# A change to a kernel

A Trainium2 kernel in raw Bass for eight cores. Each change is traced through the code before it is run; then its result is given, and at the end why.

## The inputs

From the reference program:

~~~python
kernel_name = 'mk_prb_d1_jaxref_r8_5e906a'
~~~

The reference program's inputs, by name, type and shape, before any split over the cores:

~~~text
L0_attn_x: float32 [2, 1024, 512]
L0_attn_Wq: float32 [512, 16, 32]
L0_attn_bq: float32 [16, 32]
L0_attn_Wk: float32 [512, 16, 8]
L0_attn_bk: float32 [16, 8]
L0_attn_Wv: float32 [512, 16, 8]
L0_attn_bv: float32 [16, 8]
L0_ffn_w1: float32 [1792, 512]
L0_ffn_w1_scale: float32 [14, 4]
L0_ffn_w3: float32 [1792, 512]
L0_ffn_w3_scale: float32 [14, 4]
L0_ffn_w2: float32 [512, 1792]
L0_ffn_w2_scale: float32 [4, 14]
~~~

## The kernel

This version passes the check below. Lines that stand in the diff are not repeated here, as marked.

~~~python
from contextlib import ExitStack
import concourse.bass as bass
from concourse import mybir
F32 = mybir.dt.float32
BF16 = mybir.dt.bfloat16
F32R = mybir.dt.float32r
ALU = mybir.AluOpType
ACT = mybir.ActivationFunctionType
AX = mybir.AxisListType
# ... lines 10 to 48 stand in the diff
        def sb(name, shape, dt=F32):
            return ctx.enter_context(nc.sbuf_tensor(name, shape, dt))
        def ps(name, shape):
            return ctx.enter_context(nc.psum_tensor(name, shape, F32))
        def sem(name):
            return ctx.enter_context(nc.semaphore(name))
        acc = sb("acc", [P, TILES, E])
        xn = sb("xn", [P, TILES, E])
        xT_hi = sb("xT_hi", [P, KB, T], F32R)
        xT_lo = sb("xT_lo", [P, KB, T], F32R)
        w_raw = sb("w_raw", [P, NBLK, MATS, E])
        gu_hi = sb("gu_hi", [P, GU_RING, 2, E], F32R)
        gu_lo = sb("gu_lo", [P, GU_RING, 2, E], F32R)
        dn_hi = sb("dn_hi", [P, DN_RING, E], F32R)
        dn_lo = sb("dn_lo", [P, DN_RING, E], F32R)
# ... lines 64 to 88 stand in the diff
        guess = sb("guess", [P, TILES])
        rstd = sb("rstd", [P, TILES])
        newton = sb("newton", [P, TILES])
        eps = sb("eps", [P, 1])
        warm = sb("warm", [P, 2])
        products = wq_raw[:].rearrange("p kb n -> p (kb n)")
        ps_g = ps("ps_g", [P, 2, BANK])
        ps_u = ps("ps_u", [P, 2, BANK])
        ps_y = ps("ps_y", [P, TILES, BANK])
# ... lines 98 to 119 stand in the diff
        def by_kb(w):
# ... lines 121 to 126 stand in the diff
                sp.dma_start(w_raw[:, n, GATE:UP + 1], w_all[n, :, GATE:UP + 1]).then_inc(gu_in[n], 16)
# ... lines 128 to 154 stand in the diff
            load_down(NBLK - 1)
            for i, (t, cols) in enumerate(OUT_PIECES):
                sp.wait_ge(acc_done, i + 1)
                sp.dma_start(out_tiles[t][:, cols], acc[:, t, cols]).then_inc(stored, 16)
# ... lines 159 to 181 stand in the diff
                parts = [(kb, a, w) for a, w in ((xT_hi, wq_hi), (xT_lo, wq_hi), (xT_hi, wq_lo)) for kb in range(KB)]
                pe.wait_ge(wq_hi_done, 1)
# ... lines 184 to 191 stand in the diff
                    if n >= 2:
                        pe.wait_ge(freed, n - 1)
                    pe.wait_ge(gu_hi_done, gu_count(n, m))
                    parts = [(kb, w, xt) for w, xt in ((gu_hi, xT_hi), (gu_hi, xT_lo), (gu_lo, xT_hi))
                             for kb in range(KB)]
                    for i, (kb, w, xt) in enumerate(parts):
                        if i == 2 * KB:
                            pe.wait_ge(gu_lo_done, gu_count(n, m))
# ... lines 200 to 250 stand in the diff
            def gate_up_hi(n):
                act.wait_ge(gu_scaled, gu_count(n, UP))
                if n >= GU_RING:
                    act.wait_ge(u_done, n - GU_RING + 1)
                nc.scalar.copy(gu_hi[:, n % GU_RING], w_raw[:, n, GATE:UP + 1]).then_inc(gu_hi_done, 1)
            def down_scale(n):
                act.wait_ge(dn_in[n], 16)
                for j in range(KB):
                    w = w_raw[:, n, DOWN, j * P:(j + 1) * P]
                    s = DOWN * KB + j
                    last = nc.scalar.mul(w, w, scale[:, n, s:s + 1])
                last.then_inc(dn_scaled_act, 1)
            def down_hi(n):
                if n in DN_SCALED_BY_ACT:
                    act.wait_ge(dn_scaled_act, upto(DN_SCALED_BY_ACT, n))
                else:
                    act.wait_ge(dn_scaled_dve, n + 1)
                if n >= DN_RING:
                    act.wait_ge(y_done, n - DN_RING + 1)
                nc.scalar.copy(dn_hi[:, n % DN_RING], w_raw[:, n, DOWN]).then_inc(dn_hi_done, 1)
            def move_queries():
                act.wait_ge(q_done, TILES)
                nc.scalar.copy(query[:], ps_y[:, :, 0:DH]).then_inc(q_moved, 1)
            def silu(n):
                act.wait_ge(g_done, n + 1)
                if n >= H_RING:
                    act.wait_ge(prod_done, n - H_RING + 1)
                nc.scalar.activation(gate[:, n % H_RING], ps_g[:, n % 2, 0:T], ACT.Silu).then_inc(silu_done, 1)
            def hidden_hi(n):
                act.wait_ge(prod_done, n + 1)
                if n >= H_RING:
                    act.wait_ge(y_done, n - H_RING + 1)
                nc.scalar.copy(h_hi[:, n % H_RING], ps_u[:, n % 2, 0:T]).then_inc(hhi_done, 1)
            act.wait_ge(eps_set, 1)
# ... lines 285 to 307 stand in the diff
                    act.wait_ge(exp_ready, 1)
                    nc.scalar.activation(scores[:], scores[:], ACT.Exp, scale=float(D) ** -0.5).then_inc(exp_done, 1)
# ... lines 310 to 316 stand in the diff
                for later in DN_SCALE_AT.get(n, []):
                    down_scale(later)
        @block.gpsimd
        def _(pool):
            def gate_up_lo(n):
                pool.wait_ge(gu_hi_done, gu_count(n, UP))
                nc.gpsimd.tensor_tensor(gu_lo[:, n % GU_RING], w_raw[:, n, GATE:UP + 1],
                                        gu_hi[:, n % GU_RING].bitcast(F32), ALU.subtract).then_inc(gu_lo_done, 1)
            def down_lo(n):
                pool.wait_ge(dn_hi_done, n + 1)
                nc.gpsimd.tensor_tensor(dn_lo[:, n % DN_RING], w_raw[:, n, DOWN], dn_hi[:, n % DN_RING].bitcast(F32),
# ... lines 328 to 336 stand in the diff
                    pool.wait_ge(gu_hi_done, gu_count(n, m))
                    nc.gpsimd.tensor_tensor(gu_lo[:, n, m], w_raw[:, n, m], gu_hi[:, n, m].bitcast(F32), ALU.subtract
                                            ).then_inc(gu_lo_done, 1)
            for n in range(NBLK):
                for later in SPLIT_AT.get(n, [])[:1]:
                    gate_up_lo(later)
                for later in DN_SPLIT_AT.get(n, []):
                    down_lo(later)
                for later in SPLIT_AT.get(n, [])[1:]:
                    gate_up_lo(later)
        @block.vector
        def _(dve):
            def layernorm_step(what, t):
# ... lines 350 to 361 stand in the diff
                    step = nc.vector.tensor_scalar(half_var[:, one], mean_var[:, t, 1:2], EPS, -0.5, ALU.add, ALU.mult)
                elif what == "guess":
                    dve.wait_ge(sqrt_done, t + 1)
# ... lines 365 to 376 stand in the diff
                nc.vector.tensor_scalar(xn[:, t], acc[:, t], mean_var[:, t, 0:1], rstd[:, t:t + 1],
                                        ALU.subtract, ALU.mult).then_inc(xn_done, 1)
# ... lines 379 to 385 stand in the diff
                    dve.wait_ge(gu_in[n], 16)
                if n == 0 and m == GATE:
                    dve.wait_ge(scale_copied, 1)
                w = by_kb(w_raw[:, n, m])
                nc.vector.tensor_tensor(w, w, scale_operand(scale_ps[:, n], m * KB, KB), ALU.mult
                                        ).then_inc(gu_scaled, 1)
            def scale_gate_up(n):
                dve.wait_ge(gu_in[n], 16)
                w = w_raw[:, n, GATE:UP + 1].rearrange("p m (kb n) -> p (m kb) n", kb=KB)
                nc.vector.tensor_tensor(w, w, scale_operand(scale_ps[:, n], 0, 2 * KB), ALU.mult).then_inc(gu_scaled, 1)
            def scale_down(n):
                dve.wait_ge(dn_in[n], 16)
                w = by_kb(w_raw[:, n, DOWN])
                nc.vector.tensor_tensor(w, w, scale_operand(scale_ps[:, n], DOWN * KB, KB), ALU.mult
                                        ).then_inc(dn_scaled_dve, 1)
            def hidden_product(n):
                dve.wait_ge(silu_done, n + 1)
                dve.wait_ge(u_done, n + 1)
                up = ps_u[:, n % 2, 0:T]
                nc.vector.tensor_tensor(up, gate[:, n % H_RING], up, ALU.mult).then_inc(prod_done, 1)
            def hidden_lo(n):
                dve.wait_ge(hhi_done, n + 1)
                if n >= H_RING:
                    dve.wait_ge(y_done, n - H_RING + 1)
                nc.vector.tensor_tensor(h_lo[:, n % H_RING], ps_u[:, n % 2, 0:T], h_hi[:, n % H_RING].bitcast(F32),
                                        ALU.subtract).then_inc(hlo_done, 1)
            def sum_query_weights():
                dve.wait_ge(wq_in, 16)
                nc.vector.tensor_reduce(wq_sum[:], wq_raw[:].rearrange("p kb (n r) -> p kb n r", r=REP), AX.X,
                                        ALU.add).then_inc(wq_summed, 1)
# ... lines 416 to 425 stand in the diff
                ins.then_inc(att_ops, 1)
            def att_wait():
# ... lines 428 to 445 stand in the diff
                                               k.unsqueeze(1).broadcast_to([P, D, D, HKV]), ALU.mult))
            def score_sums(t):
                att_wait()
                att_op(nc.vector.tensor_reduce(scores[:, t], deh, AX.X, ALU.add))
            def subtract_top():
                att_wait()
                att_op(nc.vector.tensor_reduce(top[:], scores[:], AX.X, ALU.max))
                att_wait()
                nc.vector.tensor_tensor(scores[:], scores[:], top[:].unsqueeze(3).broadcast_to([P, TILES, D, D]),
                                        ALU.subtract).then_inc(exp_ready, 1)
            def softmax_total():
                dve.wait_ge(exp_done, 1)
                att_op(nc.vector.tensor_reduce(total[:], scores[:], AX.X, ALU.add))
                att_wait()
                att_op(nc.vector.reciprocal(total[:], total[:]))
            def value_products(t):
                att_wait()
                v = ps_kv[:, t, DH:2 * DH].rearrange("p (e h) -> p h e", e=D)
                att_op(nc.vector.tensor_tensor(dhe, scores[:, t].unsqueeze(2).broadcast_to([P, D, HKV, D]),
                                               v.unsqueeze(1).broadcast_to([P, D, HKV, D]), ALU.mult))
            def value_sums(t):
                att_wait()
                att_op(nc.vector.tensor_reduce(att_out[:, t].rearrange("p (d h) -> p d h", d=D), dhe, AX.X, ALU.add))
            def add_attention():
                att_wait()
                o = att_out[:].rearrange("p t (d h) -> p t d h", d=D)
                att_op(nc.vector.tensor_tensor(o, o, total[:].unsqueeze(3).broadcast_to([P, TILES, D, HKV]), ALU.mult))
                att_wait()
                a = acc[:].rearrange("p t (n r) -> p t n r", r=REP)
# ... lines 475 to 483 stand in the diff
                6: [subtract_top],
                7: [softmax_total],
                8: [lambda: value_products(0)],
# ... lines 487 to 520 stand in the diff
           L0_ffn_w1, L0_ffn_w1_scale, L0_ffn_w3, L0_ffn_w3_scale, L0_ffn_w2, L0_ffn_w2_scale):
    import numpy as np
    import concourse.bacc as bacc
    from concourse.bass_utils import run_bass_kernel_spmd
# ... lines 525 to 530 stand in the diff
    inter, dim = w1.shape
# ... lines 532 to 541 stand in the diff
    nc = bacc.Bacc("TRN2", target_bir_lowering=False, num_devices=1)
    args = [nc.dram_tensor(name, a.shape, mybir.dt.from_np(a.dtype), kind="ExternalInput").ap()
            for name, a in in_maps[0].items()]
    out = nc.dram_tensor("out", x_parts[0].shape, F32, kind="ExternalOutput").ap()
    fused_block(nc, *args, out)
    result = run_bass_kernel_spmd(nc, in_maps, core_ids=list(range(CORES)))
    return np.stack([r["out"] for r in result.results]).reshape(x.shape)
~~~

## The check

Each version is built for the chip and then run in the instruction-level simulator with its race detector on. The run must end, and the outputs must be finite and agree with the reference within bounds. A version can fail by a data race, a semaphore race, a deadlock, NaN or inf, wrong values, a read of memory that it has not written, or a refusal by the build. The simulator fills memory that was never written with NaN and refuses most reads of bytes that still belong to an earlier tile.

## Change 1, to the kernel above

~~~diff
--- before.py
+++ after.py
@@ -10,39 +10,39 @@
 CORES = 8
 P = 128
 EPS = 1e-5
-WARM_UP = 10
+WARM_UP = 6
 GATE, UP, DOWN = 0, 1, 2
-def fused_block(nc: bass.Bass, x, wq, bq, wk, bk, wv, bv, w_all, scales, identity, out):
+def fused_block(nc: bass.Bass, x, rows, wq, wkv_all, w_all, out):
     T, E = x.shape
-    D, HKV = wk.shape[1], wk.shape[2]
-    H = wq.shape[2]
-    REP = H // HKV
+    NBLK, _, MATS, _ = w_all.shape
     KB = E // P
-    NBLK, _, MATS, _ = w_all.shape
     TILES = T // P
-    DH = D * HKV
+    DH = wkv_all.shape[3]
+    REP = wq.shape[2] // DH
+    HKV = 8
+    D = DH // HKV
     SCALES = MATS * KB
     BANK = 512
-    GU_RING, DN_RING, H_RING, DOWN_LAG = 4, 4, 3, 2
+    GU_RING, DN_RING, H_RING = 4, 4, 3
     LAST = NBLK - 1
+    BY_MATRIX = 3
     assert TILES == 2 and T <= BANK and DH == P and DH * REP == E == BANK and TILES * 2 * DH <= BANK
-    assert NBLK * SCALES <= BANK and NBLK > 8
+    assert NBLK * SCALES <= BANK and NBLK > 8 and rows.shape == (REP, 3 * DH + NBLK * SCALES)
+    SCALE_AT = {1: [3, 4], 2: [5, 6]} | {n: [n + 4] for n in range(3, NBLK - 4)}
+    SPLIT_AT = {1: [3], 2: [4, 5]} | {n: [n + 3] for n in range(3, NBLK - 3)}
+    DN_SCALE_AT = {2: [2], 3: [3, 4], 4: [5, 6]} | {n: [n + 2] for n in range(5, NBLK - 2)}
+    DN_SPLIT_AT = {1: [0], 2: [1], 3: [2], 4: [3, 4], 5: [5, 6]} | {n: [n + 1] for n in range(6, NBLK - 1)}
     DN_SCALED_BY_ACT = range(2, NBLK)
-    SCALE_AT = {0: [3], 1: [4, 5]} | {n: [n + 4] for n in range(2, NBLK - 4)}
-    SPLIT_AT = {1: [3, 4]} | {n: [n + 3] for n in range(2, NBLK - 3)}
-    DN_SCALE_AT = {1: [2], 2: [3], 3: [4], 4: [5, 6]} | {n: [n + 2] for n in range(5, NBLK - 2)}
-    DN_SPLIT_AT = {n: [n] for n in range(5)} | {5: [5, 6]} | {n: [n + 1] for n in range(6, NBLK - 1)}
+    DOWN_AT = {3: [0, 1]} | {n: [n - 2] for n in range(4, NBLK)}
     EXP_STEP = 7
-    LN_STEPS = [("stats 0", 0), ("stats 1", 0), ("moments", 0), ("stats 0", 1), ("half_var", 0), ("guess", 0),
-                ("newton", 0), ("stats 1", 1), ("rstd", 0), ("moments", 1), ("half_var", 1), ("guess", 1),
-                ("newton", 1), ("rstd", 1)]
-    HALVES = (slice(0, E // 2), slice(E // 2, E))
-    OUT_PIECES = [(0, slice(0, E)), (1, slice(0, 3 * E // 4)), (1, slice(3 * E // 4, E))]
+    LN_STEPS = [("stats", 0), ("moments", 0), ("half_var", 0), ("stats", 1), ("guess", 0), ("newton", 0), ("rstd", 0),
+                ("moments", 1), ("half_var", 1), ("guess", 1), ("newton", 1), ("rstd", 1)]
+    OUT_PIECES = [(0, slice(0, E)), (1, slice(0, E // 2)), (1, slice(E // 2, E))]
+    ROW_BQ, ROW_BKV, ROW_SCALES = slice(0, DH), slice(DH, 3 * DH), slice(3 * DH, 3 * DH + NBLK * SCALES)
     x_tiles = x.rearrange("(t p) e -> t p e", p=P)
     out_tiles = out.rearrange("(t p) e -> t p e", p=P)
     def upto(blocks, n):
         return sum(b <= n for b in blocks)
-    BY_MATRIX = 3
     def gu_count(n, m):
         return 2 * n + m + 1 if n < BY_MATRIX else BY_MATRIX + n + 1
     with ExitStack() as ctx:
@@ -64,25 +64,24 @@
         gate = sb("gate", [P, H_RING, T])
         h_hi = sb("h_hi", [P, H_RING, T], F32R)
         h_lo = sb("h_lo", [P, H_RING, T], F32R)
-        wq_raw = sb("wq_raw", [P, KB, D * H])
+        wq_raw = sb("wq_raw", [P, KB, DH * REP])
         wq_sum = sb("wq_sum", [P, KB, DH])
-        wkv = sb("wkv", [P, 2, KB, DH])
+        wkv = sb("wkv", [P, KB, 2, DH])
         wq_hi = sb("wq_hi", [P, KB, DH], F32R)
         wq_lo = sb("wq_lo", [P, KB, DH], F32R)
         wkv_hi = sb("wkv_hi", [P, KB, 2, DH], F32R)
         wkv_lo = sb("wkv_lo", [P, KB, 2, DH], F32R)
-        bq_raw = sb("bq_raw", [P, D * H])
-        bq_sum = sb("bq_sum", [P, DH])
-        bkv = sb("bkv", [P, 2 * DH])
+        row = sb("row", [REP, 3 * DH + NBLK * SCALES])
         scale = sb("scale", [P, NBLK, SCALES])
         warm_up = sb("warm_up", [P, BANK], BF16)
         ident = sb("ident", [P, P])
+        ones = sb("ones", [P, P])
         query = sb("query", [P, TILES, DH])
         scores = sb("scores", [P, TILES, D, D])
         top = sb("top", [P, TILES, D])
         total = sb("total", [P, TILES, D])
         att_out = sb("att_out", [P, TILES, DH])
-        stats = sb("stats", [P, TILES, 2, 6])
+        stats = sb("stats", [P, TILES, 6])
         mean_var = sb("mean_var", [P, TILES, 2])
         half_var = sb("half_var", [P, TILES])
         std = sb("std", [P, TILES])
@@ -98,22 +97,22 @@
         ps_kv = ps("ps_kv", [P, TILES, 2 * DH])
         ps_scale = ps("ps_scale", [P, BANK])
         scale_ps = ps_scale[:, 0:NBLK * SCALES].rearrange("p (n s) -> p n s", n=NBLK)
-        x_in = [[sem(f"x_in{t}_{half}") for half in range(2)] for t in range(TILES)]
+        x_in = [sem(f"x_in{t}") for t in range(TILES)]
         gu_in = [sem(f"gu_in{n}") for n in range(NBLK)]
         dn_in = [sem(f"dn_in{n}") for n in range(NBLK)]
-        wkv_in = [sem(s) for s in ("wk_in", "wv_in")]
-        scale_in, ident_in, wq_in, bias_in, stored = (
-            sem(s) for s in ("scale_in", "ident_in", "wq_in", "bias_in", "stored"))
-        warm_up_set, eps_set, ln_ops, sqrt_done, xn_done, t_done, xhi_done, xlo_done = (
-            sem(s) for s in ("warm_up_set", "eps_set", "ln_ops", "sqrt_done", "xn_done", "t_done", "xhi_done", "xlo_done"))
-        scale_copied = sem("scale_copied")
+        rows_in, wkv_in, wq_in, stored = (sem(s) for s in ("rows_in", "wkv_in", "wq_in", "stored"))
+        warm_up_set, eps_set, ones_set, ident_set, ln_ops, sqrt_done, xn_done, t_done, xhi_done, xlo_done = (
+            sem(s) for s in ("warm_up_set", "eps_set", "ones_set", "ident_set", "ln_ops", "sqrt_done", "xn_done", "t_done",
+                             "xhi_done", "xlo_done"))
+        scale_spread, scale_copied = (sem(s) for s in ("scale_spread", "scale_copied"))
         gu_scaled, gu_hi_done, gu_lo_done = (sem(s) for s in ("gu_scaled", "gu_hi_done", "gu_lo_done"))
         dn_scaled_dve, dn_scaled_act, dn_hi_done, dn_lo_done = (
             sem(s) for s in ("dn_scaled_dve", "dn_scaled_act", "dn_hi_done", "dn_lo_done"))
-        wkv_hi_done, wkv_lo_done, wq_summed, wq_hi_done, wq_lo_done, bq_summed = (
-            sem(s) for s in ("wkv_hi_done", "wkv_lo_done", "wq_summed", "wq_hi_done", "wq_lo_done", "bq_summed"))
-        g_done, u_done, silu_done, prod_done, hhi_done, hlo_done, y_done, acc_done = (
-            sem(s) for s in ("g_done", "u_done", "silu_done", "prod_done", "hhi_done", "hlo_done", "y_done", "acc_done"))
+        wkv_hi_done, wkv_lo_done, wq_summed, wq_hi_done, wq_lo_done = (
+            sem(s) for s in ("wkv_hi_done", "wkv_lo_done", "wq_summed", "wq_hi_done", "wq_lo_done"))
+        g_done, u_done, silu_done, prod_done, hhi_done, hlo_done, y_done, tile_done, acc_done = (
+            sem(s) for s in ("g_done", "u_done", "silu_done", "prod_done", "hhi_done", "hlo_done", "y_done", "tile_done",
+                             "acc_done"))
         kv_done, q_done, q_moved, att_ops, exp_ready, exp_done = (
             sem(s) for s in ("kv_done", "q_done", "q_moved", "att_ops", "exp_ready", "exp_done"))
         block = ctx.enter_context(nc.Block())
@@ -121,6 +120,7 @@
             return w.rearrange("p (kb n) -> p kb n", kb=KB)
         def scale_operand(scales_of_block, first, count):
             return scales_of_block[:, first:first + count].unsqueeze(2).broadcast_to([P, count, P])
+        KB_HALVES = (slice(0, KB // 2), slice(KB // 2, KB))
         @block.sync
         def _(sp):
             def load_gate_up(n):
@@ -128,27 +128,14 @@
             def load_down(n):
                 sp.dma_start(w_raw[:, n, DOWN], w_all[n, :, DOWN]).then_inc(dn_in[n], 16)
             for t in range(TILES):
-                for half, cols in enumerate(HALVES):
-                    sp.dma_start(acc[:, t, cols], x_tiles[t][:, cols]).then_inc(x_in[t][half], 16)
-            for m, w in enumerate((wk, wv)):
-                sp.dma_start(wkv[:, m], w.rearrange("(kb p) d h -> p kb (d h)", p=P)).then_inc(wkv_in[m], 16)
-            sp.dma_start(ident[:], identity).then_inc(ident_in, 16)
-            sp.dma_start(scale[:], scales.rearrange("(o n) s -> o n s", o=1).broadcast_to([P, NBLK, SCALES])
-                         ).then_inc(scale_in, 16)
-            load_gate_up(0)
-            load_gate_up(1)
-            sp.dma_start(wq_raw[:], wq.rearrange("(kb p) d h -> p kb (d h)", p=P)).then_inc(wq_in, 16)
-            load_gate_up(2)
+                sp.dma_start(acc[:, t], x_tiles[t]).then_inc(x_in[t], 16)
+            sp.dma_start(row[:], rows).then_inc(rows_in, 16)
+            sp.dma_start(wkv[:], wkv_all).then_inc(wkv_in, 16)
+            for n in range(3):
+                load_gate_up(n)
+            sp.dma_start(wq_raw[:], wq).then_inc(wq_in, 16)
             load_down(0)
-            sp.dma_start(bq_raw[:], bq.rearrange("(o d) h -> o (d h)", o=1).broadcast_to([P, D * H])
-                         ).then_inc(bias_in, 16)
-            sp.dma_start(bkv[:, 0:DH], bk.rearrange("(o d) h -> o (d h)", o=1).broadcast_to([P, DH])
-                         ).then_inc(bias_in, 16)
-            sp.dma_start(bkv[:, DH:], bv.rearrange("(o d) h -> o (d h)", o=1).broadcast_to([P, DH])
-                         ).then_inc(bias_in, 16)
-            load_gate_up(3)
-            load_down(1)
-            for n in range(4, NBLK):
+            for n in range(3, NBLK):
                 load_gate_up(n)
                 load_down(n - 2)
             load_down(NBLK - 2)
@@ -159,23 +146,45 @@
             sp.wait_ge(stored, 16 * len(OUT_PIECES))
         @block.tensor
         def _(pe):
+            def warm(count):
+                for _i in range(count):
+                    pe.matmul(ps_g[:, 0, :], warm_up[:, 0:P], warm_up[:], start=True, stop=True)
             def transpose_tile(t):
                 pe.wait_ge(xn_done, t + 1)
                 for kb in range(KB):
-                    last = pe.transpose(ps_y[:, t, kb * P:(kb + 1) * P], xn[:, t, kb * P:(kb + 1) * P], ident[:])
+                    last = pe.transpose(ps_u[:, t, kb * P:(kb + 1) * P], xn[:, t, kb * P:(kb + 1) * P], ident[:])
                 last.then_inc(t_done, 1)
-            def keys_values(t):
+            def key_value_bias():
+                pe.wait_ge(rows_in, 16)
+                pe.wait_ge(ones_set, 1)
+                pe.matmul(ps_kv[:], ones[0:REP, :], row[:, ROW_BKV].unsqueeze(1).broadcast_to([REP, TILES, 2 * DH]),
+                          start=True, stop=False)
+            def spread_scales():
+                pe.matmul(ps_scale[:, 0:NBLK * SCALES], ones[0:REP, :], row[:, ROW_SCALES], start=True, stop=True
+                          ).then_inc(scale_spread, 1)
+            def query_bias():
+                for t in range(TILES):
+                    pe.matmul(ps_y[:, t, 0:DH], ones[0:REP, :], row[:, ROW_BQ], start=True, stop=False)
+            def keys_values_hi(t):
                 cols = slice(t * P, (t + 1) * P)
-                parts = [(kb, a, w) for a, w in ((xT_hi, wkv_hi), (xT_lo, wkv_hi), (xT_hi, wkv_lo)) for kb in range(KB)]
                 pe.wait_ge(xhi_done, t + 1)
-                pe.wait_ge(wkv_hi_done, 2)
-                for i, (kb, a, w) in enumerate(parts):
-                    if i == KB:
-                        pe.wait_ge(xlo_done, t + 1)
-                    if i == 2 * KB:
-                        pe.wait_ge(wkv_lo_done, 2)
-                    last = pe.matmul(ps_kv[:, t, :], a[:, kb, cols], w[:, kb].rearrange("p m n -> p (m n)"),
-                                     start=(i == 0), stop=(i == len(parts) - 1))
+                for kb in range(KB):
+                    if t == 0 and kb % 2 == 0:
+                        pe.wait_ge(wkv_hi_done, kb // 2 + 1)
+                    pe.matmul(ps_kv[:, t, :], xT_hi[:, kb, cols], wkv_hi[:, kb].rearrange("p m n -> p (m n)"),
+                              start=False, stop=False)
+                pe.wait_ge(xlo_done, t + 1)
+                for kb in range(KB):
+                    pe.matmul(ps_kv[:, t, :], xT_lo[:, kb, cols], wkv_hi[:, kb].rearrange("p m n -> p (m n)"),
+                              start=False, stop=False)
+            def keys_values_lo():
+                for half, kbs in enumerate(KB_HALVES):
+                    pe.wait_ge(wkv_lo_done, half + 1)
+                    for t in range(TILES):
+                        for kb in range(kbs.start, kbs.stop):
+                            last = pe.matmul(ps_kv[:, t, :], xT_hi[:, kb, t * P:(t + 1) * P],
+                                             wkv_lo[:, kb].rearrange("p m n -> p (m n)"), start=False,
+                                             stop=kb == KB - 1 and t == TILES - 1)
                 last.then_inc(kv_done, 1)
             def queries(t):
                 cols = slice(t * P, (t + 1) * P)
@@ -184,8 +193,8 @@
                 for i, (kb, a, w) in enumerate(parts):
                     if i == 2 * KB:
                         pe.wait_ge(wq_lo_done, 1)
-                    last = pe.matmul(ps_y[:, t, 0:DH], a[:, kb, cols], w[:, kb, :],
-                                     start=(i == 0), stop=(i == len(parts) - 1))
+                    last = pe.matmul(ps_y[:, t, 0:DH], a[:, kb, cols], w[:, kb, :], start=False,
+                                     stop=(i == len(parts) - 1))
                 last.then_inc(q_done, 1)
             def gate_up(n):
                 for m, ps_m, done, freed in ((GATE, ps_g, g_done, silu_done), (UP, ps_u, u_done, hlo_done)):
@@ -200,51 +209,67 @@
                         last = pe.matmul(ps_m[:, n % 2, 0:T], w[:, n % GU_RING, m, kb * P:(kb + 1) * P], xt[:, kb, :],
                                          start=(i == 0), stop=(i == len(parts) - 1))
                     last.then_inc(done, 1)
+            def down_parts(n):
+                hi, lo = h_hi[:, n % H_RING], h_lo[:, n % H_RING]
+                w_hi, w_lo = dn_hi[:, n % DN_RING], dn_lo[:, n % DN_RING]
+                return [(hi, w_hi), (hi, w_lo), (lo, w_hi)]
+            def down_tile(n, t, first=False, final=False):
+                for i, (h, w) in enumerate(down_parts(n)):
+                    last = pe.matmul(ps_y[:, t, :], h[:, t * P:(t + 1) * P], w, start=first and i == 0,
+                                     stop=final and i == 2)
+                return last
+            def wait_down(n):
+                pe.wait_ge(dn_lo_done, n + 1)
+                pe.wait_ge(hlo_done, n + 1)
             def down(n):
                 if n == 0:
                     pe.wait_ge(q_moved, 1)
-                pe.wait_ge(dn_lo_done, n + 1)
-                pe.wait_ge(hlo_done, n + 1)
-                hi, lo = h_hi[:, n % H_RING], h_lo[:, n % H_RING]
-                w_hi, w_lo = dn_hi[:, n % DN_RING], dn_lo[:, n % DN_RING]
-                parts = [(hi, w_hi), (hi, w_lo), (lo, w_hi)]
-                if n < LAST:
-                    for t in range(TILES):
-                        for i, (h, w) in enumerate(parts):
-                            last = pe.matmul(ps_y[:, t, :], h[:, t * P:(t + 1) * P], w, start=(n == 0 and i == 0),
-                                             stop=False)
-                    last.then_inc(y_done, 1)
-                else:
-                    for t, cols in OUT_PIECES:
-                        for i, (h, w) in enumerate(parts):
-                            last = pe.matmul(ps_y[:, t, cols], h[:, t * P:(t + 1) * P], w[:, cols], start=False,
-                                             stop=(i == len(parts) - 1 and cols.stop == E))
-                        last.then_inc(y_done, 1)
+                wait_down(n)
+                for t in range(TILES):
+                    last = down_tile(n, t, first=n == 0)
+                last.then_inc(y_done, 1)
+            def last_downs():
+                wait_down(LAST - 1)
+                down_tile(LAST - 1, 0)
+                wait_down(LAST)
+                down_tile(LAST, 0, final=True).then_inc(tile_done, 1)
+                down_tile(LAST - 1, 1)
+                down_tile(LAST, 1, final=True).then_inc(tile_done, 1)
             pe.wait_ge(warm_up_set, 1)
-            for i in range(WARM_UP):
-                pe.matmul(ps_g[:, 0, :], warm_up[:, 0:P], warm_up[:], start=True, stop=True)
-            pe.wait_ge(ident_in, 16)
+            warm(WARM_UP)
+            key_value_bias()
+            pe.wait_ge(ident_set, 1)
+            transpose_tile(0)
+            spread_scales()
+            query_bias()
+            warm(2)
+            transpose_tile(1)
             for t in range(TILES):
-                transpose_tile(t)
-            for t in range(TILES):
-                keys_values(t)
+                keys_values_hi(t)
+            keys_values_lo()
             for n in range(NBLK):
                 gate_up(n)
-                if n == 1:
+                if n == 2:
                     for t in range(TILES):
                         queries(t)
-                if DOWN_LAG <= n < LAST:
-                    down(n - DOWN_LAG)
-            for n in range(LAST - DOWN_LAG, NBLK):
-                down(n)
+                for earlier in DOWN_AT.get(n, []):
+                    down(earlier)
+            last_downs()
         @block.scalar
         def _(act):
             def square_root(t):
                 act.wait_ge(ln_ops, LN_STEPS.index(("moments", t)) + 1)
                 nc.scalar.activation(std[:, t:t + 1], mean_var[:, t, 1:2], ACT.Sqrt, bias=eps[:]).then_inc(sqrt_done, 1)
+            def key_value_weights_hi(half):
+                act.wait_ge(wkv_in, 16)
+                kbs = KB_HALVES[half]
+                nc.scalar.copy(wkv_hi[:, kbs], wkv[:, kbs]).then_inc(wkv_hi_done, 1)
             def x_hi(t):
                 act.wait_ge(t_done, t + 1)
-                nc.scalar.copy(xT_hi[:, :, t * P:(t + 1) * P], by_kb(ps_y[:, t, :])).then_inc(xhi_done, 1)
+                nc.scalar.copy(xT_hi[:, :, t * P:(t + 1) * P], by_kb(ps_u[:, t, :])).then_inc(xhi_done, 1)
+            def copy_scales():
+                act.wait_ge(scale_spread, 1)
+                nc.scalar.copy(scale[:], scale_ps).then_inc(scale_copied, 1)
             def matrix_hi(n, m):
                 act.wait_ge(gu_scaled, gu_count(n, m))
                 nc.scalar.copy(gu_hi[:, n, m], w_raw[:, n, m]).then_inc(gu_hi_done, 1)
@@ -285,23 +310,23 @@
             nc.scalar.activation(warm[:, 0:1], eps[:], ACT.Sqrt, bias=eps[:])
             for t in range(TILES):
                 square_root(t)
-                act.wait_ge(wkv_in[t], 16)
-                nc.scalar.copy(wkv_hi[:, :, t], wkv[:, t]).then_inc(wkv_hi_done, 1)
-            act.wait_ge(scale_in, 16)
-            nc.scalar.copy(scale_ps, scale[:]).then_inc(scale_copied, 1)
-            for t in range(TILES):
-                x_hi(t)
-            for n in range(2):
-                for m in (GATE, UP):
-                    matrix_hi(n, m)
+            key_value_weights_hi(0)
+            x_hi(0)
+            key_value_weights_hi(1)
+            copy_scales()
+            x_hi(1)
+            matrix_hi(0, GATE)
             nc.scalar.activation(warm[:, 1:2], eps[:], ACT.Silu)
-            act.wait_ge(wq_summed, 1)
-            nc.scalar.copy(wq_hi[:], wq_sum[:]).then_inc(wq_hi_done, 1)
+            matrix_hi(0, UP)
+            matrix_hi(1, GATE)
+            matrix_hi(1, UP)
             for n in range(NBLK):
                 silu(n)
                 if n == 0:
                     matrix_hi(2, GATE)
                     matrix_hi(2, UP)
+                    act.wait_ge(wq_summed, 1)
+                    nc.scalar.copy(wq_hi[:], wq_sum[:]).then_inc(wq_hi_done, 1)
                 for later in SPLIT_AT.get(n, [])[:1]:
                     gate_up_hi(later)
                 if n == EXP_STEP:
@@ -310,7 +335,7 @@
                 for later in DN_SPLIT_AT.get(n, []):
                     down_hi(later)
                 hidden_hi(n)
-                if n == 1:
+                if n == 2:
                     move_queries()
                 for later in SPLIT_AT.get(n, [])[1:]:
                     gate_up_hi(later)
@@ -328,9 +353,14 @@
                                         ALU.subtract).then_inc(dn_lo_done, 1)
             nc.gpsimd.memset(warm_up[:], 0.0).then_inc(warm_up_set, 1)
             nc.gpsimd.memset(eps[:], EPS).then_inc(eps_set, 1)
-            for m in range(2):
-                pool.wait_ge(wkv_hi_done, m + 1)
-                nc.gpsimd.tensor_tensor(wkv_lo[:, :, m], wkv[:, m], wkv_hi[:, :, m].bitcast(F32), ALU.subtract
+            nc.gpsimd.memset(ones[:], 1.0).then_inc(ones_set, 1)
+            pool.wait_ge(ones_set, 1)
+            nc.gpsimd.affine_select(ident[:], ones[:], pattern=[[-1, P]], base=0, channel_multiplier=1,
+                                    compare_op=ALU.is_equal, fill=0.0).then_inc(ident_set, 1)
+            pool.wait_ge(xn_done, TILES)
+            for half, kbs in enumerate(KB_HALVES):
+                pool.wait_ge(wkv_hi_done, half + 1)
+                nc.gpsimd.tensor_tensor(wkv_lo[:, kbs], wkv[:, kbs], wkv_hi[:, kbs].bitcast(F32), ALU.subtract
                                         ).then_inc(wkv_lo_done, 1)
             for n in range(BY_MATRIX):
                 for m in (GATE, UP):
@@ -350,12 +380,11 @@
                 def after(*steps):
                     dve.wait_ge(ln_ops, max(LN_STEPS.index((step, t)) + 1 for step in steps))
                 one = slice(t, t + 1)
-                if what in ("stats 0", "stats 1"):
-                    half = int(what[-1])
-                    dve.wait_ge(x_in[t][half], 16)
-                    step = nc.vector.bn_stats(stats[:, t, half], acc[:, t, HALVES[half]])
+                if what == "stats":
+                    dve.wait_ge(x_in[t], 16)
+                    step = nc.vector.bn_stats(stats[:, t], acc[:, t])
                 elif what == "moments":
-                    after("stats 0", "stats 1")
+                    after("stats")
                     step = nc.vector.bn_aggr(mean_var[:, t], stats[:, t])
                 elif what == "half_var":
                     after("moments")
@@ -365,12 +394,11 @@
                     step = nc.vector.reciprocal(guess[:, one], std[:, one])
                 elif what == "newton":
                     after("half_var", "guess")
-                    step = nc.vector.scalar_tensor_tensor(out=newton[:, one], in0=guess[:, one], scalar=guess[:, one],
-                                                          in1=half_var[:, one], op0=ALU.mult, op1=ALU.mult)
+                    step = nc.vector.tensor_scalar(newton[:, one], guess[:, one], guess[:, one], half_var[:, one],
+                                                   ALU.mult, ALU.mult)
                 elif what == "rstd":
                     after("newton")
-                    step = nc.vector.scalar_tensor_tensor(out=rstd[:, one], in0=newton[:, one], scalar=1.5,
-                                                          in1=guess[:, one], op0=ALU.add, op1=ALU.mult)
+                    step = nc.vector.tensor_scalar(rstd[:, one], newton[:, one], 1.5, guess[:, one], ALU.add, ALU.mult)
                 step.then_inc(ln_ops, 1)
             def normalize(t):
                 dve.wait_ge(ln_ops, LN_STEPS.index(("rstd", t)) + 1)
@@ -379,7 +407,7 @@
             def x_lo(t):
                 dve.wait_ge(xhi_done, t + 1)
                 cols = slice(t * P, (t + 1) * P)
-                nc.vector.tensor_tensor(xT_lo[:, :, cols], by_kb(ps_y[:, t, :]), xT_hi[:, :, cols].bitcast(F32),
+                nc.vector.tensor_tensor(xT_lo[:, :, cols], by_kb(ps_u[:, t, :]), xT_hi[:, :, cols].bitcast(F32),
                                         ALU.subtract).then_inc(xlo_done, 1)
             def scale_matrix(n, m):
                 if m == GATE:
@@ -416,10 +444,6 @@
             def query_weights_lo():
                 dve.wait_ge(wq_hi_done, 1)
                 nc.vector.tensor_tensor(wq_lo[:], wq_sum[:], wq_hi[:].bitcast(F32), ALU.subtract).then_inc(wq_lo_done, 1)
-            def sum_query_bias():
-                dve.wait_ge(bias_in, 48)
-                nc.vector.tensor_reduce(bq_sum[:], bq_raw[:].rearrange("p (n r) -> p n r", r=REP), AX.X, ALU.add
-                                        ).then_inc(bq_summed, 1)
             att = [0]
             def att_op(ins):
                 att[0] += 1
@@ -428,18 +452,12 @@
                 dve.wait_ge(att_ops, att[0])
             deh = products.rearrange("p (d e h) -> p d e h", d=D, e=D)
             dhe = products.rearrange("p (d h e) -> p d h e", d=D, h=HKV)
-            def key_value_bias():
-                dve.wait_ge(kv_done, TILES)
-                dve.wait_ge(bias_in, 48)
-                att_op(nc.vector.tensor_tensor(ps_kv[:], ps_kv[:],
-                                               bkv[:].unsqueeze(1).broadcast_to([P, TILES, 2 * DH]), ALU.add))
-            def query_bias():
-                dve.wait_ge(q_moved, 1)
-                dve.wait_ge(bq_summed, 1)
-                att_op(nc.vector.tensor_tensor(query[:], query[:], bq_sum[:].unsqueeze(1).broadcast_to([P, TILES, DH]),
-                                               ALU.add))
             def key_products(t):
-                att_wait()
+                if t == 0:
+                    dve.wait_ge(kv_done, 1)
+                    dve.wait_ge(q_moved, 1)
+                else:
+                    att_wait()
                 q = query[:, t].rearrange("p (d h) -> p d h", d=D)
                 k = ps_kv[:, t, 0:DH].rearrange("p (e h) -> p e h", e=D)
                 att_op(nc.vector.tensor_tensor(deh, q.unsqueeze(2).broadcast_to([P, D, D, HKV]),
@@ -475,9 +493,9 @@
                 att_op(nc.vector.tensor_tensor(a, a, att_out[:].unsqueeze(3).broadcast_to([P, TILES, DH, REP]),
                                                ALU.add))
             after_step = {
-                0: [lambda: scale_down(1)],
-                1: [sum_query_bias, key_value_bias],
-                2: [query_bias, lambda: key_products(0)],
+                0: [query_weights_lo, lambda: scale_down(0)],
+                1: [lambda: scale_down(1)],
+                2: [lambda: key_products(0)],
                 3: [lambda: score_sums(0)],
                 4: [lambda: key_products(1)],
                 5: [lambda: score_sums(1)],
@@ -487,34 +505,31 @@
                 9: [lambda: value_sums(0)],
                 10: [lambda: value_products(1)],
                 11: [lambda: value_sums(1)],
-                13: [add_attention],
+                12: [add_attention],
             }
             for what, t in LN_STEPS:
                 layernorm_step(what, t)
-                if (what, t) == ("moments", 1):
+                if (what, t) == ("rstd", 0):
                     normalize(0)
             normalize(1)
             x_lo(0)
             scale_matrix(0, GATE)
             x_lo(1)
-            scale_matrix(0, UP)
-            scale_matrix(1, GATE)
-            scale_matrix(1, UP)
+            for n, m in ((0, UP), (1, GATE), (1, UP), (2, GATE), (2, UP)):
+                scale_matrix(n, m)
             sum_query_weights()
-            scale_matrix(2, GATE)
-            scale_matrix(2, UP)
-            query_weights_lo()
-            scale_down(0)
             for n in range(NBLK):
                 hidden_product(n)
-                for later in SCALE_AT.get(n, []):
+                for later in SCALE_AT.get(n, [])[:1]:
                     scale_gate_up(later)
                 hidden_lo(n)
+                for later in SCALE_AT.get(n, [])[1:]:
+                    scale_gate_up(later)
                 for piece in after_step.get(n, []):
                     piece()
             att_wait()
             for i, (t, cols) in enumerate(OUT_PIECES):
-                dve.wait_ge(y_done, LAST + max(j for j, piece in enumerate(OUT_PIECES) if piece[0] == t) + 1)
+                dve.wait_ge(tile_done, t + 1)
                 nc.vector.tensor_tensor(acc[:, t, cols], acc[:, t, cols], ps_y[:, t, cols], ALU.add
                                         ).then_inc(acc_done, 1)
 def kernel(L0_attn_x, L0_attn_Wq, L0_attn_bq, L0_attn_Wk, L0_attn_bk, L0_attn_Wv, L0_attn_bv,
@@ -525,6 +540,9 @@
     def rows_first(w):
         n, k = w.shape
         return w.reshape(n // P, P, k // P, P).transpose(0, 3, 2, 1).reshape(n // P, P, k)
+    def k_blocks(w):
+        w = np.asarray(w)
+        return w.reshape(w.shape[0] // P, P, -1).transpose(1, 0, 2)
     x = np.asarray(L0_attn_x)
     x_parts = x.reshape(CORES, -1, x.shape[-1])
     w1, w3, w2 = (np.asarray(w) for w in (L0_ffn_w1, L0_ffn_w3, L0_ffn_w2))
@@ -532,10 +550,14 @@
     w_all = np.stack([rows_first(w1), rows_first(w3), w2.T.reshape(inter // P, P, dim)], axis=2)
     scales = np.concatenate([np.asarray(L0_ffn_w1_scale), np.asarray(L0_ffn_w3_scale),
                              np.asarray(L0_ffn_w2_scale).T], axis=1)
+    bq, bk, bv = (np.asarray(b).reshape(-1) for b in (L0_attn_bq, L0_attn_bk, L0_attn_bv))
+    kv = bk.size
+    rows = np.zeros((bq.size // kv, 3 * kv + scales.size), np.float32)
+    rows[:, :kv] = bq.reshape(kv, -1).T
+    rows[0, kv:] = np.concatenate([bk, bv, scales.reshape(-1)])
     shared = {
-        "wq": L0_attn_Wq, "bq": L0_attn_bq, "wk": L0_attn_Wk, "bk": L0_attn_bk,
-        "wv": L0_attn_Wv, "bv": L0_attn_bv, "w_all": w_all, "scales": scales,
-        "identity": np.eye(P, dtype=np.float32),
+        "rows": rows, "wq": k_blocks(L0_attn_Wq), "wkv_all": np.stack([k_blocks(L0_attn_Wk), k_blocks(L0_attn_Wv)], axis=2),
+        "w_all": w_all,
     }
     shared = {name: np.ascontiguousarray(a) for name, a in shared.items()}
     in_maps = [{"x": np.ascontiguousarray(part), **shared} for part in x_parts]
~~~

### Trace

1. Hunks in order.
- Constants: WARM_UP 6; HKV=8 literal; new SCALE_AT, SPLIT_AT, DN_* and DOWN_AT tables; 12 LN_STEPS; OUT_PIECES halves.
- Buffers: `row` [REP, ...], `ones`, `wkv` as [P,KB,2,DH], `stats` [P,TILES,6]; bias tiles gone.
- Semaphores: `rows_in`, `ones_set`, `ident_set`, `scale_spread`, `tile_done`; one `x_in` per tile.
- sync: fewer DMAs.
- tensor: bias and scales by matmul with `ones`; transposes into `ps_u`; keys/values split; queries after block 2; `last_downs`.
- scalar: `copy_scales` from PSUM to `scale`; split `wkv_hi` copies; later query work.
- gpsimd: `ones`, `ident`, `wkv_lo` halves.
- vector: one `bn_stats`, tensor_scalar Newton steps, new order, `tile_done` waits.
- host: packed inputs.

2. Is HKV=8 the right shape? The assert gives DH=128, REP=4, E=512, KB=4. `products` holds KB*512 = 2048 elements and is viewed as D*D*HKV = 128*D against a broadcast of the same shape, so the passing version needed D=16, HKV=8. The literal agrees. Host arguments x, rows, wq, wkv_all, w_all match the signature order. `np.stack(..., axis=2)` gives (P,KB,2,DH), so `wkv_all.shape[3]` is 128, and wq is (P,4,512), giving REP 4.

3. Do the packed rows mean the same? `bq.reshape(kv,-1).T` is (4,128), and the sum over 4 partitions by `ones[0:REP]` is the sum over r, as `"(n r)"` sums it. bk, bv and scales sit in row 0, with rows 1 to 3 zeroed by `np.zeros`. All bytes of `row` arrive by one DMA, and PE waits `rows_in` 16 and `ones_set` 1. `spread_scales` and `query_bias` follow on the same queue, behind those waits.

4. Written bits. `ps_kv` is 2*256 = 512 fp32, one bank. The bias matmul names all 512 columns with start=True; every later one has start=False. The Trainium skill's PSUM page says such a matmul adds where the bit is set, so both tiles accumulate on the bias. Only the last matmul stops, in the same bank, and that page gives last_mm no effect. In `ps_y`, `query_bias` opens bank t, queries add, and `down(0)` restarts each bank with first=True after `q_moved` 1. No transpose touches `ps_y` now, so its bias survives.

5. Transposes in `ps_u`: can gate_up(0) UP overwrite bank 0 while it is still read? `keys_values_hi` waits `xhi_done` and `xlo_done` t+1 for t=0 and 1, so both readers of both banks are finished. transpose_tile(1) writes bank 1 while ACT/DVE read bank 0, and x_lo(t) waits x_hi(t). No shared bank there.

6. `ps_scale`: PE writes, ACT waits `scale_spread` 1 and reads, and DVE's first read in scale_matrix(0, GATE) waits `scale_copied` 1. Reads do not overlap. Down scaling on ACT reads `scale`, which ACT itself now writes; is that ordered? `down_scale(2)` waits only `dn_in[2]`. But ACT's earlier matrix_hi(0, GATE) waits `gu_scaled` 1, incremented by the DVE instruction that waited `scale_copied`. The write's completion is therefore known to ACT.

7. Identity: value p - j compared with 0 keeps 1.0 on the diagonal and fills 0.0. gpsimd waits `ones_set` 1 before reading, PE waits `ident_set` 1. Pool's new wait `xn_done` 2 depends on DVE and x loads, plus `eps_set` issued before. No cycle.

8. Layer norm. Tile 0: stats, moments (wait 1), half_var (wait 2), stats tile 1, guess (sqrt_done 1), newton (wait max(3,5)=5), rstd (wait 6), normalize(0) wait 7. Tile 1: moments waits 4, square_root(1) waits 8, and normalize(1) waits 12. newton = guess*guess*half_var and rstd = (newton+1.5)*guess keep the formula; the two pointer scalars share F32. One bn_stats covers 512 elements into 6 values; the Trainium skill does not say the limit of that instruction.

9. Prologue order. ACT: two roots, wkv_hi half 0, x_hi(0), half 1, copy_scales, x_hi(1). PE: transpose 0, scales, query bias, two warm matmuls in `ps_g` bank 0, transpose 1. Each ACT wait on PE is met by a PE item that does not need a later ACT item. `keys_values_lo` increments `kv_done` once, and DVE waits 1. wkv_lo waits 1 and 2 match two increments.

10. Early blocks. DVE n=0: product, hidden_lo, query_weights_lo (needs ACT's wq_hi in its n=0, after gu_scaled 5 and 6 already given), scale_down(0). ACT n=1: gate_up_hi(3) waits 7; DVE scales 3 after product(1), before hidden_lo(1). down_hi(0) waits dn_scaled_dve 1. ACT n=2: gate_up_hi(4) waits 8 and u_done 1; scaled after hidden_lo(1). hidden_hi(2), then move_queries waits q_done 2 from PE after gate_up(2). DVE key_products(0) waits q_moved after hidden_lo(2), so nothing circles. Overwriting `wq_raw` is behind q_moved, hence behind wq_summed.

11. Middle. ACT n=3 hidden_hi waits y_done 1; PE issues down(0), down(1) after gate_up(3). n=4: hidden_hi waits 2. n=5: down_hi(6) waits y_done 3, from down(2) at PE n=4, needing dn_lo 3 (Pool n=3) and hlo 3. General n: down_hi(n+1) needs y_done n-2 from down(n-3) at PE n-1. gate_up_hi(n+3) finds its scaling in DVE's trip n-1. gu_lo ring reuse is behind gu_hi, which waited u_done.

12. End. DOWN_AT reaches down(LAST-2), so y_done totals LAST-1. The largest waits are down_hi(LAST): LAST-3, and hidden_hi/lo(LAST): LAST-2. Tile 0 gets LAST-1 and LAST, then tile_done 1; tile 1 then uses another bank, so DVE's read of `ps_y` bank 0 does not meet PE. tile_done 2 gates both halves of tile 1. Three acc_done increments match three stores. Loads cover down 0, then 1 to NBLK-3, NBLK-2, NBLK-1.

13. Names: the local `warm` function on PE hides the tensor only there; ACT keeps the tensor. `add_attention` at trip 12 is earlier than the former 13, so it is reached.

14. Nothing found stays open. The riskiest new access is ACT's read of `scale`, which it wrote itself; `act.wait_ge(gu_scaled, ...)` closes it through `scale_copied`. Residual doubt lies in the builder's view of the 512-wide bn_stats and the fp32 broadcast matmul. The forecast is a pass.

Verdict before the run: it passes the check (chance of passing: 85 in 100).

### Result

The version passed the check. It also gave the right result on a Trainium2 chip.

## Why change 1 passed

A near version failed with a data race:

~~~text
PsumBankConflict: PSUM bank conflict (core 0): DVE READ(ps_y) and the earlier PE WRITE(ps_y) both use PSUM bank 5, partitions 0-31, and nothing orders them: the earlier instruction is PE instruction #491 and engine DVE is only synchronized with PE instructions through #488.
Prior Instruction I-711 :  PE Matmult out=[dt.float32@ps_y_set+768:[[1024, 128], [1, 256]]] in=[dt.float32r@dn_hi_set+768:[[2048, 128], [1, 256]], dt.float32r@h_lo_set+384:[[768, 128], [1, 128]]] start_tensor_calc=False stop_tensor_calc=True tile_size=(128, 128) tile_position=(0, 0)  update:S[piece_done]++1
[cut]
~~~

From that version to this one (the hunks that bear on the fault; one other is left out):

~~~diff
--- before.py
+++ after.py
@@ -214,7 +214,7 @@
                 w_hi, w_lo = dn_hi[:, n % DN_RING], dn_lo[:, n % DN_RING]
                 return [(hi, w_hi), (hi, w_lo), (lo, w_hi)]
-            def down_tile(n, t, cols=slice(0, E), first=False, final=False):
+            def down_tile(n, t, first=False, final=False):
                 for i, (h, w) in enumerate(down_parts(n)):
-                    last = pe.matmul(ps_y[:, t, cols], h[:, t * P:(t + 1) * P], w[:, cols], start=first and i == 0,
+                    last = pe.matmul(ps_y[:, t, :], h[:, t * P:(t + 1) * P], w, start=first and i == 0,
                                      stop=final and i == 2)
                 return last
@@ -233,8 +233,7 @@
                 down_tile(LAST - 1, 0)
                 wait_down(LAST)
-                for t, cols in OUT_PIECES:
-                    if t == 1 and cols.start == 0:
-                        down_tile(LAST - 1, 1)
-                    down_tile(LAST, t, cols, final=cols.stop == E).then_inc(piece_done, 1)
+                down_tile(LAST, 0, final=True).then_inc(tile_done, 1)
+                down_tile(LAST - 1, 1)
+                down_tile(LAST, 1, final=True).then_inc(tile_done, 1)
             pe.wait_ge(warm_up_set, 1)
             warm(WARM_UP)
@@ -531,5 +530,5 @@
             att_wait()
             for i, (t, cols) in enumerate(OUT_PIECES):
-                dve.wait_ge(piece_done, i + 1)
+                dve.wait_ge(tile_done, t + 1)
                 nc.vector.tensor_tensor(acc[:, t, cols], acc[:, t, cols], ps_y[:, t, cols], ALU.add
                                         ).then_inc(acc_done, 1)
~~~

The easiest place to break is the tail, where PE finishes `ps_y` while DVE starts adding it to `acc`. In this version `down_tile(LAST, 1, final=True).then_inc(tile_done, 1)` fires once, after the last matmul of tile 1. Both halves of that tile wait for it through `dve.wait_ge(tile_done, t + 1)`, which is 2. Tile 0 may be read after count 1 while PE continues, because tile 1 is another bank.

The near version cut tile 1's last product into two column pieces and let DVE start at `piece_done` 2. PE then still had the three matmuls of columns 256 to 511 to write. The message shows this: PE #491 writes `ps_y_set+768` (512 + 256, tile 1's second half) and gives `piece_done`, while DVE is synchronized only through #488, three matmuls earlier. The DVE instruction is cut from the message. It is likely the add of tile 1's first half, `slice(0, E // 2)`.

The deciding rule is in the PSUM page of the Trainium skill, and the message applies it: two engines may not use one bank and quadrant at once, even at disjoint columns. The kernel before the change kept it by waiting on `y_done` for the largest piece index of the same tile.

The trace in hindsight. The forecast was right. Step 12 decided it: it put the two tiles in different banks and noted that `tile_done` 2 gates both halves of tile 1, which is exactly what the near version lacked. Step 14 named ACT's read of `scale` as the riskiest access, and its closing line holds. The pass and the correct chip result settle the two doubts left open there, the 512-wide `bn_stats` and the broadcast fp32 bias matmul. Step 13's claim that trip 12 is reached rests on the former kernel reaching trip 13, since the assert gives only `NBLK > 8`.

To carry over. When a change splits or regroups the last accumulation and its evacuation, check that the reader's wait covers every matmul still to be written into that PSUM bank and quadrant, not only those of the columns it reads, or that the matmuls it leaves out wait for the reader.
